# Reworked tail of the group-norm statistics and start of the scan: block split between engines, last batch's mean and variance, PE filler matmuls, final scan step's matmul order

A Trainium2 kernel in raw Bass, reviewed for correctness before it was run.

## The reference

~~~python
import numpy as np
import jax
import jax.numpy as jnp
def _softmax(x, axis=-1):
    return jax.nn.softmax(x, axis=axis)
def _gelu(x):
    return jax.nn.gelu(x, approximate=True)
def _silu(x):
    return jax.nn.silu(x)
def _sigmoid(x):
    return jax.nn.sigmoid(x)
def _layernorm(x, axis=-1, eps=1e-05):
    m = jnp.mean(x, axis=axis, keepdims=True)
    v = jnp.var(x, axis=axis, keepdims=True)
    return (x - m) / jnp.sqrt(v + eps)
def _scatter_add(tgt, idx, src, axis=0):
    return tgt.at[idx].add(src)
def _segment_sum(src, seg, n):
    return jax.ops.segment_sum(src, seg, n)
kernel_name = 'mk_conv_preact_d1_conv_nchw2048_r4_e35d4c'
def setup_inputs(seed: int=0):
    np.random.seed(seed)
    _w = jnp.asarray
    def _rec_inputs():
        import jax
        import jax.numpy as jnp
        _gk = jax.random.key(seed)
        x = -0.0004039 + 1 * jax.random.normal(jax.random.fold_in(_gk, 1), (4, 512, 32, 48), jnp.float32)
        return x
    x = _rec_inputs()
    def _L0_conv_setup():
        import jax, jax.numpy as jnp
        import numpy as np
        key = jax.random.key(seed)
        k1, k2, k3 = jax.random.split(key, 3)
        N, C, H, W = (4, 512, 32, 48)
        feature = jax.random.normal(k1, (N, C, H, W), dtype=jnp.float32)
        conv_w = jax.random.normal(k2, (C, C, 1, 9), dtype=jnp.float32) * 0.01
        conv_b = jax.random.normal(k3, (C,), dtype=jnp.float32) * 0.01
        prelu_a = jnp.asarray(0.25, dtype=jnp.float32)
        return {'feature': feature, 'conv_w': conv_w, 'conv_b': conv_b, 'prelu_a': prelu_a}
    _L0_conv_all = _L0_conv_setup()
    _L0_conv_in = {k: v for k, v in _L0_conv_all.items() if k in ('conv_w', 'conv_b', 'prelu_a')}
    del _L0_conv_all
    return {'x': x, 'L0_conv_conv_w': _L0_conv_in['conv_w'], 'L0_conv_conv_b': _L0_conv_in['conv_b'], 'L0_conv_prelu_a': _L0_conv_in['prelu_a']}
def reference(x, L0_conv_conv_w, L0_conv_conv_b, L0_conv_prelu_a):
    import jax
    import jax.numpy as jnp
    def _L0_conv_ref(feature, conv_w, conv_b, prelu_a):
        import jax, jax.numpy as jnp
        import numpy as np
        Wc = conv_w[:, :, 0, 4]
        def step(prev, x_i):
            y = jnp.einsum('oc,nch->noh', Wc, prev) + conv_b[None, :, None]
            y = jnp.where(y >= 0, y, prelu_a * y)
            cur = y + x_i
            return (cur, cur)
        x = jnp.moveaxis(feature, 3, 0)
        _, fwd_rest = jax.lax.scan(step, x[0], x[1:])
        fl = jnp.concatenate([x[0:1], fwd_rest], axis=0)
        _, bwd_rest = jax.lax.scan(step, fl[-1], fl[:-1], reverse=True)
        out = jnp.concatenate([bwd_rest, fl[-1:]], axis=0)
        return jnp.moveaxis(out, 0, 3)
    def _gn(v, G=32, eps=1e-05):
        B_, C_, H_, W_ = v.shape
        g = v.reshape(B_, G, C_ // G, H_, W_)
        m = jnp.mean(g, axis=(2, 3, 4), keepdims=True)
        s = jnp.var(g, axis=(2, 3, 4), keepdims=True)
        return ((g - m) / jnp.sqrt(s + eps)).reshape(v.shape)
    def _ln_c(v, eps=1e-06):
        m = jnp.mean(v, axis=1, keepdims=True)
        s = jnp.var(v, axis=1, keepdims=True)
        return (v - m) / jnp.sqrt(s + eps)
    def _ln_t(v, eps=1e-05):
        m = jnp.mean(v, axis=-1, keepdims=True)
        s = jnp.var(v, axis=-1, keepdims=True)
        return (v - m) / jnp.sqrt(s + eps)
    def _to_tokens(v):
        B_, C_, H_, W_ = v.shape
        return v.reshape(B_, C_, H_ * W_).transpose(0, 2, 1)
    def _from_tokens(t, like):
        B_, C_, H_, W_ = like.shape
        return t.transpose(0, 2, 1).reshape(B_, C_, H_, W_)
    x = x + _L0_conv_ref(_gn(x), L0_conv_conv_w, L0_conv_conv_b, L0_conv_prelu_a)
    return x
_drawn_inputs = setup_inputs
def setup_inputs(seed=0):
    import zlib
    import numpy as np
    out = dict(_drawn_inputs(seed))
    spreads = {}
    factors = {'L0_conv_conv_b': 8.0}
    for name, (base, spread) in spreads.items():
        noise = np.random.default_rng([zlib.crc32(name.encode()), seed]).standard_normal(out[name].shape)
        drawn = base * np.exp(spread * noise) if base else spread * noise
        out[name] = jnp.asarray(drawn.astype(out[name].dtype))
    for name, factor in factors.items():
        out[name] = (out[name] * factor).astype(out[name].dtype)
    return out
~~~

## The kernel before

This version passed the check below.

~~~python
from contextlib import ExitStack
import concourse.bass as bass
from concourse import mybir
ALU = mybir.AluOpType
ACT = mybir.ActivationFunctionType
F32 = mybir.dt.float32
P = 128
GROUP = 16
EPS = 1e-5
UNITS = [(0, 0), (0, 1), (0, 2), (0, 3), (1, 0), (1, 1), (1, 2), (2, 0), (3, 0),
         (2, 1), (3, 1), (2, 2), (3, 2), (1, 3), (2, 3), (3, 3)]
LAST_UNITS = [(0, 0), (0, 1), (1, 0), (1, 1), (2, 0), (2, 1), (3, 0), (3, 1),
              (0, 2), (1, 2), (2, 2), (3, 2), (0, 3), (1, 3), (2, 3), (3, 3)]
FIRST = [[(0, 0)], [(0, 1)],
         [(1, 0), (0, 2), (0, 3), (1, 1), (2, 0), (1, 2), (2, 1),
          (3, 0), (3, 1), (2, 2), (3, 2), (1, 3), (2, 3), (3, 3)]]
ORDER = [("part", 0), ("whole", 0), ("part", 1), ("part", 2), ("whole", 1), ("whole", 2), ("part", 3), ("whole", 3)]
PIECES = {13: [16, 32], 14: [32, 16], 15: [16, 16, 16]}
BY_ACT = {**{b: (0, 32) for b in range(0, 12, 2)}, 13: (0, 16), 14: (32, 48)}
LAST_ORDER = [(what, o) for o in range(4) for what in ("part", "whole")]
BATCHES = [(0, 0, 4), (1, 0, 4), (2, 0, 4), (3, 0, 3), (3, 3, 4)]
KEEP_UP = {(9, 0): 8, (12, 0): 2, (13, 1): 2, (14, 0): 2, (14, 1): 2}
SPREAD = [16, 16, 16, 32, 64]
EARLY = 8
CHUNK = 4
APART = 3
OWN = 3
LATER = 10
AHEAD = 2
PER_STEP = [3, 3, 3, 3, 2, 2, 2]
def scan_program(nc, x, w, par, out):
    KT, N, _, W, H = x.shape
    COLS = N * H
    FEAT = KT * COLS
    C = KT * P
    FWD = W - 1
    STEPS = 2 * FWD
    NBLK = KT * N
    BLK = W * H
    UNIT = 16
    FULL = UNIT * H
    LAST = len(BATCHES) - 1
    assert KT == 4 and N == 4 and W == 48 and FEAT == FULL
    with ExitStack() as ctx:
        def sb(name, shape):
            return ctx.enter_context(nc.sbuf_tensor(name, shape, F32))
        def sem(name):
            return ctx.enter_context(nc.semaphore(name))
        xin = sb("xin", [P, KT, N, W, H])
        state = sb("state", [P, W, KT, COLS])
        w_t = sb("w_t", [P, KT, C])
        above = sb("above", [P, 2, KT, COLS])
        below = sb("below", [P, 2, KT, COLS])
        same_group = sb("same_group", [P, P])
        params = sb("params", [P, KT + 1])
        centre = sb("centre", [P, P])
        negative = sb("negative", [P, KT + 1])
        minus_half = sb("minus_half", [P, N])
        eps = sb("eps", [P, 1])
        bstat = sb("bstat", [P, NBLK, 10, 3])
        chan = sb("chan", [P, KT, N, 2])
        dev2 = sb("dev2", [P, KT, N])
        var_eps = sb("var_eps", [P, KT, N])
        mean = sb("mean", [P, KT, N])
        rstd = sb("rstd", [P, KT, N])
        psum = ctx.enter_context(nc.psum_tensor("psum", [P, 8, FULL], F32))
        idle = psum[:, 5, 0:P]
        def spread(t, bank, at):
            k, n0, n1 = BATCHES[t]
            size = (n1 - n0) * SPREAD[t]
            return psum[:, bank, at:at + 2 * size].rearrange("p (v n r) -> p v n r", v=2, n=n1 - n0)
        def gsums(t):
            return spread(t, 7 if t == LAST else 6, 0)
        def gmean(t):
            return gsums(t)[:, 0]
        def gvar(t):
            return gsums(t)[:, 1]
        def gdev(t):
            return spread(t, 5 if t == LAST else 4, P)[:, 0]
        def pieces(b):
            return PIECES.get(b, [W])
        x_loaded = [[sem(f"x_loaded{b}_{i}") for i in range(len(pieces(b)))] for b in range(NBLK)]
        w_loaded = [sem(f"w_loaded{k}") for k in range(KT)]
        params_loaded = sem("params_loaded")
        negated = sem("negated")
        counts_step = sem("counts_step")
        counts_set = sem("counts_set")
        group_step = sem("group_step")
        group_made = sem("group_made")
        act_step = sem("act_step")
        act_stats = sem("act_stats")
        stats_done = sem("stats_done")
        chan_done = sem("chan_done")
        dev_done = sem("dev_done")
        centre_step = sem("centre_step")
        centre_made = sem("centre_made")
        dev2_done = sem("dev2_done")
        last_dev2_done = sem("last_dev2_done")
        gvar_done = sem("gvar_done")
        var_done = sem("var_done")
        last_var_done = sem("last_var_done")
        mean_kept = sem("mean_kept")
        rstd_done = sem("rstd_done")
        centred = sem("centred")
        early_done = sem("early_done")
        first_done = sem("first_done")
        norm_done = sem("norm_done")
        tile_done = sem("tile_done")
        above_done = sem("above_done")
        below_done = sem("below_done")
        part_done = sem("part_done")
        state_ready = sem("state_ready")
        out_ready = sem("out_ready")
        input_added = sem("input_added")
        early_stored = sem("early_stored")
        stored = sem("stored")
        SROW, XROW = W * FEAT, NBLK * BLK
        def reg(eng, value, low, high):
            return value if isinstance(value, int) else eng.snap(value, min_val=low, max_val=high)
        def ready(eng, ap):
            eng.lower_ap(ap)
            return ap
        def state_tile(eng, step, o):
            return bass.AP(state, reg(eng, step * FEAT + o * COLS, 0, SROW - COLS), [[SROW, P], [1, COLS]])
        def state_step(eng, step):
            return bass.AP(state, reg(eng, step * FEAT, 0, SROW - FEAT), [[SROW, P], [H, NBLK], [1, H]])
        def xin_step(eng, step):
            return bass.AP(xin, reg(eng, step * H, 0, BLK - H), [[XROW, P], [BLK, NBLK], [1, H]])
        def source(j, forward):
            return j if forward else j * -1 + STEPS
        def target(j, forward):
            return j + 1 if forward else j * -1 + (STEPS - 1)
        def loop(eng, first, last, body):
            n = (last - first) // 2
            if n > 1:
                with eng.Fori(0, n) as turn:
                    for u in range(2):
                        body(turn * 2 + (first + u), (first + u) % 2)
                first += 2 * n
            for j in range(first, last):
                body(j, j % 2)
        def units(b):
            found = []
            begin = 0
            mine = BY_ACT.get(b, (0, 0))
            for i, size in enumerate(pieces(b)):
                w0 = begin
                begin += size
                while w0 < begin:
                    by_act = w0 == mine[0] and mine[1] > 0
                    w1 = mine[1] if by_act else w0 + UNIT
                    assert w1 <= begin
                    found.append((w0, w1, i, by_act))
                    w0 = w1
            return found
        def record(b, i):
            return sum(1 if by_act else 2 for _, _, _, by_act in units(b)[:i])
        def x_part(b, w0, w1):
            return xin[:, b // N, b % N, w0:w1, :].rearrange("p w h -> p (w h)")
        act_blocks = [b for b in range(NBLK) if any(u[3] for u in units(b))]
        free = {step: state[:, W - step, :, :] for step in range(1, APART + 1)}
        block = ctx.enter_context(nc.Block())
        @block.sync
        def _(sp):
            for b in range(NBLK):
                w0 = 0
                for i, size in enumerate(pieces(b)):
                    sp.dma_start(xin[:, b // N, b % N, w0:w0 + size, :],
                                 x[b // N, b % N, :, w0:w0 + size, :]).then_inc(x_loaded[b][i], 16)
                    w0 += size
            for k in range(KT):
                sp.dma_start(w_t[:, k, :], w[k * P:(k + 1) * P, :]).then_inc(w_loaded[k], 16)
            for i in range(FWD):
                step = W - 1 - i
                sp.wait_ge(out_ready, i + 1)
                sp.dma_start(out[step], free[step] if step in free else state[:, step, :, :]).then_inc(
                    early_stored if i < APART else stored, 16)
            sp.wait_ge(state_ready, 4 * (STEPS - 1) + KT - 1)
            sp.dma_start(out[0, :, 0:KT - 1, :], state[:, 0, 0:KT - 1, :]).then_inc(stored, 16)
            sp.wait_ge(state_ready, 4 * STEPS)
            sp.dma_start(out[0, :, KT - 1, :], state[:, 0, KT - 1, :]).then_inc(stored, 16)
            sp.wait_ge(early_stored, 16 * APART)
            sp.wait_ge(stored, 16 * (FWD - APART + 2))
        @block.tensor
        def _(pe):
            def spread_over(t, values):
                k, n0, n1 = BATCHES[t]
                return values[:, k, n0:n1].unsqueeze(2).to_broadcast([P, n1 - n0, SPREAD[t]])
            def group_deviations(t):
                pe.wait_ge(chan_done, t + 1)
                nc.tensor.matmul(gdev(t), centre[:, :], spread_over(t, chan[:, :, :, 0]),
                                 start=True, stop=True).then_inc(dev_done, 1)
            def group_sums(t):
                k, n0, n1 = BATCHES[t]
                if 0 < t < LAST:
                    pe.wait_ge(var_done, t)
                both = chan[:, k, n0:n1, :].rearrange("p n v -> p v n").unsqueeze(3)
                nc.tensor.matmul(gsums(t), same_group[:, :], both.to_broadcast([P, 2, n1 - n0, SPREAD[t]]),
                                 start=True, stop=False)
            def group_variances(t):
                pe.wait_ge(*((last_dev2_done, 1) if t == LAST else (dev2_done, t + 1)))
                nc.tensor.matmul(gvar(t), same_group[:, :], spread_over(t, dev2),
                                 start=False, stop=True).then_inc(gvar_done, 1)
            def keep_up(b, i):
                pe.wait_ge(x_loaded[b][i], 16)
                with pe.Fori(0, KEEP_UP[b, i]):
                    for _ in range(2):
                        nc.tensor.matmul(idle, same_group[:, :], same_group[:, :], start=True, stop=True)
            def first_units(units):
                for k, o in units:
                    if o == 0:
                        pe.wait_ge(w_loaded[k], 16)
                        if k < KT - 1:
                            pe.wait_ge(early_done, k * (EARLY // CHUNK) + 1)
                        else:
                            pe.wait_ge(first_done, 1)
                    mm = nc.tensor.matmul(psum[:, o, 0:COLS], w_t[:, k, o * P:(o + 1) * P], state[:, 0, k, :],
                                          start=k == 0, stop=k == KT - 1)
                    if k == KT - 1:
                        mm.then_inc(tile_done, 1)
            pe.wait_ge(group_made, 1)
            pe.wait_ge(centre_made, 1)
            for t in range(2):
                group_deviations(t)
                group_sums(t)
                group_variances(t)
            keep_up(9, 0)
            group_deviations(2)
            group_sums(2)
            group_variances(2)
            for b, i in ((12, 0), (13, 1), (14, 0), (14, 1)):
                keep_up(b, i)
            group_deviations(3)
            group_sums(3)
            first_units(FIRST[0])
            group_deviations(4)
            group_variances(3)
            group_sums(4)
            first_units(FIRST[1])
            group_variances(4)
            first_units(FIRST[2])
            def slot(forward, units=UNITS):
                def body(j, par):
                    xs = [ready(pe, state_tile(pe, source(j, forward), k)) for k in range(KT)]
                    before = [reg(pe, j * 4 + (k - 3), 1, 4 * STEPS) for k in range(KT)]
                    seen = set()
                    for k, o in units:
                        if k not in seen:
                            seen.add(k)
                            pe.wait_ge(state_ready, before[k])
                        mm = nc.tensor.matmul(psum[:, 4 * par + o, 0:COLS], w_t[:, k, o * P:(o + 1) * P],
                                              xs[k], start=k == 0, stop=k == 3)
                        if k == 3:
                            mm.then_inc(tile_done, 1)
                return body
            loop(pe, 1, FWD, slot(True))
            loop(pe, FWD, STEPS - 1, slot(False))
            slot(False, LAST_UNITS)(STEPS - 1, (STEPS - 1) % 2)
        @block.scalar
        def _(act):
            act.dma_start(params[:, :], par[:, :]).then_inc(params_loaded, 16)
            act.wait_ge(counts_set, 4)
            junk = state[:, W - 2:W, :, :].rearrange("p w k c -> p (w k c)")
            def unit_stats(nth):
                b = act_blocks[nth]
                i, (w0, w1, piece, _) = next((i, u) for i, u in enumerate(units(b)) if u[3])
                rec = bstat[:, b, record(b, i), :]
                size = (w1 - w0) * H
                act.wait_ge(x_loaded[b][piece], 16)
                nc.scalar.activation(junk[:, 0:size], x_part(b, w0, w1), ACT.Identity, scale=1.0 / size,
                                     accum_out=rec[:, 1:2]).then_inc(act_step, 1)
                act.wait_ge(act_step, nth + 1)
                nc.scalar.activation(junk[:, 0:size], x_part(b, w0, w1), ACT.Square, scale=-1.0, bias=rec[:, 1:2],
                                     accum_out=rec[:, 2:3]).then_inc(act_stats, 1)
                act.wait_ge(act_stats, nth + 1)
            def group_values(t):
                k, n0, n1 = BATCHES[t]
                act.wait_ge(dev_done, t + 1)
                nc.scalar.activation(dev2[:, k, n0:n1], gdev(t)[:, :, 0], ACT.Square).then_inc(dev2_done, 1)
                act.wait_ge(gvar_done, t + 1)
                nc.scalar.activation(var_eps[:, k, n0:n1], gvar(t)[:, :, 0], ACT.Identity,
                                     bias=eps[:, 0:1]).then_inc(var_done, 1)
                nc.scalar.activation(mean[:, k, n0:n1], gmean(t)[:, :, 0], ACT.Identity).then_inc(mean_kept, 1)
            unit_stats(0)
            act.wait_ge(params_loaded, 16)
            nc.scalar.mul(negative[:, :], params[:, :], -1.0).then_inc(negated, 1)
            unit_stats(1)
            unit_stats(2)
            group_values(0)
            unit_stats(3)
            unit_stats(4)
            group_values(1)
            unit_stats(5)
            unit_stats(6)
            group_values(2)
            unit_stats(7)
            group_values(3)
            act.wait_ge(negated, 1)
            def body(j, par):
                nth = [reg(act, j * 4 + (o + 1), 1, 4 * STEPS) for o in range(KT)]
                for o in range(KT):
                    act.wait_ge(tile_done, nth[o])
                    z = psum[:, 4 * par + o, 0:COLS]
                    nc.scalar.activation(above[:, par, o, :], z, ACT.Relu, bias=params[:, o:o + 1],
                                         scale=1.0).then_inc(above_done, 1)
                    nc.scalar.activation(below[:, par, o, :], z, ACT.Relu, bias=negative[:, o:o + 1],
                                         scale=-1.0).then_inc(below_done, 1)
            loop(act, 0, STEPS, body)
        @block.vector
        def _(dve):
            def unit_stats(b, i):
                w0, w1, piece, _ = units(b)[i]
                dve.wait_ge(x_loaded[b][piece], 16)
                return nc.vector.bn_stats(bstat[:, b, record(b, i):record(b, i) + 2, :].rearrange("p r v -> p (r v)"),
                                          x_part(b, w0, w1))
            def block_stats(b):
                for i, u in enumerate(units(b)):
                    if not u[3]:
                        last = unit_stats(b, i)
                last.then_inc(stats_done, 1)
            def channel_stats(b):
                dve.wait_ge(stats_done, b + 1)
                if b in act_blocks:
                    dve.wait_ge(act_stats, act_blocks.index(b) + 1)
                used = record(b, len(units(b)))
                return nc.vector.bn_aggr(chan[:, b // N, b % N, :],
                                         bstat[:, b, 0:used, :].rearrange("p r v -> p (r v)"))
            def normalise(n, k, w0, w1):
                return nc.vector.tensor_scalar(
                    state[:, w0:w1, k, n * H:(n + 1) * H], xin[:, k, n, w0:w1, :],
                    mean[:, k, n:n + 1], rstd[:, k, n:n + 1], ALU.subtract, ALU.mult)
            dve.wait_ge(counts_set, 4)
            for b in range(NBLK - 2):
                block_stats(b)
                if b % N != 0:
                    channel_stats(b - 1)
                if b % N == N - 1:
                    channel_stats(b).then_inc(chan_done, 1)
            b = NBLK - 1
            block_stats(b - 1)
            channel_stats(b - 2)
            unit_stats(b, 0)
            unit_stats(b, 1)
            channel_stats(b - 1).then_inc(chan_done, 1)
            unit_stats(b, 2).then_inc(stats_done, 1)
            channel_stats(b).then_inc(chan_done, 1)
            k, n = KT - 1, N - 1
            dve.wait_ge(dev_done, LAST + 1)
            nc.vector.tensor_scalar(dev2[:, k, n:N], gdev(LAST)[:, :, 0], gdev(LAST)[:, :, 0], None,
                                    ALU.mult).then_inc(last_dev2_done, 1)
            dve.wait_ge(gvar_done, LAST + 1)
            nc.vector.tensor_scalar(var_eps[:, k, n:N], gvar(LAST)[:, :, 0], EPS, None,
                                    ALU.add).then_inc(last_var_done, 1)
            nc.vector.tensor_copy(mean[:, k, n:N], gmean(LAST)[:, :, 0]).then_inc(mean_kept, 1)
            dve.wait_ge(mean_kept, LAST + 1)
            dve.wait_ge(rstd_done, LAST)
            for m in range(n):
                normalise(m, k, 0, OWN)
            dve.wait_ge(rstd_done, LAST + 1)
            normalise(n, k, 0, OWN).then_inc(first_done, 1)
            def slot(forward, order=ORDER):
                def body(j, par):
                    sts = [ready(dve, state_tile(dve, target(j, forward), o)) for o in range(KT)]
                    nth = [reg(dve, j * 4 + (o + 1), 1, 4 * STEPS) for o in range(KT)]
                    def part(o):
                        dve.wait_ge(above_done, nth[o])
                        nc.vector.tensor_tensor(sts[o], above[:, par, o, :], sts[o], ALU.add).then_inc(part_done, 1)
                    def whole(o):
                        dve.wait_ge(part_done, nth[o])
                        dve.wait_ge(below_done, nth[o])
                        nc.vector.scalar_tensor_tensor(sts[o], below[:, par, o, :], negative[:, KT:KT + 1], sts[o],
                                                       ALU.mult, ALU.add).then_inc(state_ready, 1)
                    for what, o in order:
                        (part if what == "part" else whole)(o)
                return body
            later = [(n, KT - 1, OWN, EARLY) for n in range(N)]
            later += [(n, k, w0, w0 + LATER) for w0 in range(EARLY, W, LATER) for k in range(KT) for n in range(N)]
            assert (W - EARLY) % LATER == 0
            done = [AHEAD]
            for j in range(len(later)):
                if done[-1] < len(later):
                    done.append(done[-1] + (PER_STEP[j] if j < len(PER_STEP) else 2))
            beside = len(done) - 1
            def normalise_more(first, last):
                for q, (n, k, w0, w1) in enumerate(later[first:last]):
                    ins = normalise(n, k, w0, w1)
                    if first + q == N - 1 or first + q >= N and (first + q + 1 - N) % NBLK == 0:
                        ins.then_inc(norm_done, 1)
            normalise_more(0, AHEAD)
            dve.wait_ge(first_done, 1)
            dve.wait_ge(early_done, (KT - 1) * (EARLY // CHUNK))
            dve.wait_ge(negated, 1)
            for j in range(beside):
                if j + 1 == OWN:
                    assert done[j] >= N, "normalised too late"
                    dve.wait_ge(norm_done, 1)
                if j + 1 >= EARLY and (j + 1 - EARLY) % LATER == 0:
                    chunks = 1 + (j + 1 - EARLY) // LATER
                    assert done[j] >= N + chunks * NBLK, "normalised too late"
                    dve.wait_ge(norm_done, 1 + chunks)
                slot(True)(j, j % 2)
                normalise_more(done[j], done[j + 1])
            dve.wait_ge(norm_done, 1 + (len(later) - N) // NBLK)
            loop(dve, beside, FWD, slot(True))
            def add_input(step):
                place = ready(dve, state_step(dve, step))
                return nc.vector.tensor_tensor(place, place, ready(dve, xin_step(dve, step)), ALU.add)
            def slot_out(j, par):
                slot(False)(j, par)
                add_input(source(j, False)).then_inc(out_ready, 1)
            def add_apart(step):
                nc.vector.tensor_tensor(free[step].rearrange("p k (n h) -> p (k n) h", n=N), state_step(dve, step),
                                        xin_step(dve, step), ALU.add).then_inc(out_ready, 1)
            add_input(0).then_inc(input_added, 1)
            dve.wait_ge(input_added, 1)
            loop(dve, FWD, STEPS - APART, slot_out)
            dve.wait_ge(early_stored, 16 * APART)
            dve.wait_ge(state_ready, 4 * (STEPS - APART))
            add_apart(APART)
            for j in range(STEPS - APART, STEPS - 1):
                slot(False)(j, j % 2)
                dve.wait_ge(state_ready, 4 * (j + 1))
                add_apart(target(j, False))
            slot(False, LAST_ORDER)(STEPS - 1, (STEPS - 1) % 2)
        @block.gpsimd
        def _(pool):
            nc.gpsimd.memset(bstat[:, :, :, :], float(FULL)).then_inc(counts_step, 1)
            pool.wait_ge(counts_step, 1)
            nc.gpsimd.memset(bstat[:, 0:12:2, 0, 0:1], float(2 * FULL)).then_inc(counts_set, 2)
            nc.gpsimd.memset(minus_half[:, :], -0.5).then_inc(counts_set, 1)
            nc.gpsimd.memset(eps[:, :], EPS).then_inc(counts_set, 1)
            groups = same_group[:, :].rearrange("p (a b) -> p a b", b=GROUP)
            nc.gpsimd.memset(same_group[:, :], 1.0 / GROUP).then_inc(group_step, 1)
            pool.wait_ge(group_step, 1)
            nc.gpsimd.affine_select(out=groups, in_=groups, compare_op=ALU.is_ge, fill=0.0, base=0,
                                    pattern=[[-GROUP, P // GROUP], [0, GROUP]],
                                    channel_multiplier=1).then_inc(group_step, 1)
            pool.wait_ge(group_step, 2)
            nc.gpsimd.affine_select(out=groups, in_=groups, compare_op=ALU.is_ge, fill=0.0, base=GROUP - 1,
                                    pattern=[[GROUP, P // GROUP], [0, GROUP]],
                                    channel_multiplier=-1).then_inc(group_made, 1)
            pool.wait_ge(group_made, 1)
            nc.gpsimd.tensor_scalar(centre[:, :], same_group[:, :], -1.0, None, ALU.mult).then_inc(centre_step, 1)
            pool.wait_ge(centre_step, 1)
            nc.gpsimd.affine_select(out=centre[:, :], in_=centre[:, :], compare_op=ALU.not_equal,
                                    fill=1.0 - 1.0 / GROUP, base=0, pattern=[[-1, P]],
                                    channel_multiplier=1).then_inc(centre_made, 1)
            pool.wait_ge(counts_set, 4)
            def scale(t):
                k, n0, n1 = BATCHES[t]
                pool.wait_ge(*((last_var_done, 1) if t == LAST else (var_done, t + 1)))
                nc.gpsimd.tensor_tensor(rstd[:, k, n0:n1], var_eps[:, k, n0:n1], minus_half[:, n0:n1],
                                        ALU.pow).then_inc(rstd_done, 1)
            def early(values, k, w0, w1):
                return values[:, k, :].unsqueeze(1).unsqueeze(3).to_broadcast([P, w1 - w0, N, H])
            def place(k, w0, w1):
                return state[:, w0:w1, k, :].rearrange("p w (n h) -> p w n h", n=N)
            def subtract(k, w0, w1):
                nc.gpsimd.tensor_tensor(place(k, w0, w1), xin[:, k, :, w0:w1, :].rearrange("p n w h -> p w n h"),
                                        early(mean, k, w0, w1), ALU.subtract).then_inc(centred, 1)
            def multiply(k, w0, w1, nth):
                pool.wait_ge(centred, nth)
                nc.gpsimd.tensor_tensor(place(k, w0, w1), place(k, w0, w1), early(rstd, k, w0, w1),
                                        ALU.mult).then_inc(early_done, 1)
            nth = 0
            for t in range(KT - 1):
                scale(t)
                pool.wait_ge(mean_kept, t + 1)
                pool.wait_ge(rstd_done, t + 1)
                for c in range(EARLY // CHUNK):
                    subtract(t, c * CHUNK, (c + 1) * CHUNK)
                    nth += 1
                    if (t, c) == (KT - 2, EARLY // CHUNK - 1):
                        scale(LAST - 1)
                        scale(LAST)
                    multiply(t, c * CHUNK, (c + 1) * CHUNK, nth)
def kernel(**inputs):
    import numpy as np
    import concourse.bacc as bacc
    from concourse.bass_utils import run_bass_kernel_spmd
    x = np.asarray(inputs["x"])
    N, C, H, W = x.shape
    KT = C // P
    taps = np.asarray(inputs["L0_conv_conv_w"])
    bias = np.asarray(inputs["L0_conv_conv_b"]).reshape(KT, P).T
    slope = np.broadcast_to(np.asarray(inputs["L0_conv_prelu_a"]).reshape(1, 1), (P, 1))
    arrays = {
        "in_x": x.reshape(N, KT, P, H, W).transpose(1, 0, 2, 4, 3),
        "in_w": taps[:, :, 0, taps.shape[3] // 2].T,
        "in_par": np.concatenate([bias, slope], axis=1),
    }
    arrays = {name: np.ascontiguousarray(a) for name, a in arrays.items()}
    nc = bacc.Bacc("TRN2", target_bir_lowering=False, num_devices=1, dynamic_dma_scratch_size=1024)
    aps = [nc.dram_tensor(name, a.shape, mybir.dt.from_np(a.dtype), kind="ExternalInput").ap()
           for name, a in arrays.items()]
    out = nc.dram_tensor("out_y", (W, P, KT, N * H), F32, kind="ExternalOutput").ap()
    scan_program(nc, *aps, out)
    r = run_bass_kernel_spmd(nc, [arrays], core_ids=[0])
    y = r.results[0]["out_y"].reshape(W, P, KT, N, H)
    return np.ascontiguousarray(y.transpose(3, 2, 1, 4, 0).reshape(N, C, H, W))
~~~

## The change

The change shortens the path from the last input piece to the first scan step. Work on the late blocks is divided again between ScalarE and VectorE. The last batch takes its group variance about a shift that is known early, the group average of the first-piece means, so its variance no longer needs a deviation matmul on the critical path. The first scan step is released as soon as its own column is normalised, the PE filler matmuls are retuned and moved to bank 3, and the final step uses the common matmul order.

~~~diff
--- before.py
+++ after.py
@@ -8,19 +8,17 @@
 GROUP = 16
 EPS = 1e-5
 UNITS = [(0, 0), (0, 1), (0, 2), (0, 3), (1, 0), (1, 1), (1, 2), (2, 0), (3, 0),
          (2, 1), (3, 1), (2, 2), (3, 2), (1, 3), (2, 3), (3, 3)]
-LAST_UNITS = [(0, 0), (0, 1), (1, 0), (1, 1), (2, 0), (2, 1), (3, 0), (3, 1),
-              (0, 2), (1, 2), (2, 2), (3, 2), (0, 3), (1, 3), (2, 3), (3, 3)]
-FIRST = [[(0, 0)], [(0, 1)],
-         [(1, 0), (0, 2), (0, 3), (1, 1), (2, 0), (1, 2), (2, 1),
+FIRST = [[(0, 0)],
+         [(0, 1), (1, 0), (0, 2), (0, 3), (1, 1), (2, 0), (1, 2), (2, 1),
           (3, 0), (3, 1), (2, 2), (3, 2), (1, 3), (2, 3), (3, 3)]]
 ORDER = [("part", 0), ("whole", 0), ("part", 1), ("part", 2), ("whole", 1), ("whole", 2), ("part", 3), ("whole", 3)]
-PIECES = {13: [16, 32], 14: [32, 16], 15: [16, 16, 16]}
-BY_ACT = {**{b: (0, 32) for b in range(0, 12, 2)}, 13: (0, 16), 14: (32, 48)}
+PIECES = {13: [16, 32], 14: [16, 16, 16], 15: [16, 16, 16]}
+BY_ACT = {**{b: (0, 32) for b in range(0, 12, 2)}, 12: (0, 16), 14: (0, 16), 15: (0, 16)}
 LAST_ORDER = [(what, o) for o in range(4) for what in ("part", "whole")]
 BATCHES = [(0, 0, 4), (1, 0, 4), (2, 0, 4), (3, 0, 3), (3, 3, 4)]
-KEEP_UP = {(9, 0): 8, (12, 0): 2, (13, 1): 2, (14, 0): 2, (14, 1): 2}
+KEEP_UP = {(9, 0): 6, (13, 1): 3, (14, 1): 4, (15, 1): 1}
 SPREAD = [16, 16, 16, 32, 64]
 EARLY = 8
 CHUNK = 4
 APART = 3
@@ -59,13 +57,17 @@
         eps = sb("eps", [P, 1])
         bstat = sb("bstat", [P, NBLK, 10, 3])
         chan = sb("chan", [P, KT, N, 2])
         dev2 = sb("dev2", [P, KT, N])
+        shift = sb("shift", [P, 1])
+        off = sb("off", [P, 1])
+        off2 = sb("off2", [P, 1])
+        goff2 = sb("goff2", [P, 1])
         var_eps = sb("var_eps", [P, KT, N])
         mean = sb("mean", [P, KT, N])
         rstd = sb("rstd", [P, KT, N])
         psum = ctx.enter_context(nc.psum_tensor("psum", [P, 8, FULL], F32))
-        idle = psum[:, 5, 0:P]
+        idle = psum[:, 3, 0:P]
         def spread(t, bank, at):
             k, n0, n1 = BATCHES[t]
             size = (n1 - n0) * SPREAD[t]
             return psum[:, bank, at:at + 2 * size].rearrange("p (v n r) -> p v n r", v=2, n=n1 - n0)
@@ -75,9 +77,11 @@
             return gsums(t)[:, 0]
         def gvar(t):
             return gsums(t)[:, 1]
         def gdev(t):
-            return spread(t, 5 if t == LAST else 4, P)[:, 0]
+            return spread(t, 4, P)[:, 0]
+        gshift = spread(LAST, 5, 0)[:, 0]
+        goff = spread(LAST, 5, 0)[:, 1]
         def pieces(b):
             return PIECES.get(b, [W])
         x_loaded = [[sem(f"x_loaded{b}_{i}") for i in range(len(pieces(b)))] for b in range(NBLK)]
         w_loaded = [sem(f"w_loaded{k}") for k in range(KT)]
@@ -94,9 +98,14 @@
         dev_done = sem("dev_done")
         centre_step = sem("centre_step")
         centre_made = sem("centre_made")
         dev2_done = sem("dev2_done")
-        last_dev2_done = sem("last_dev2_done")
+        gshift_done = sem("gshift_done")
+        shift_kept = sem("shift_kept")
+        off_done = sem("off_done")
+        off2_done = sem("off2_done")
+        goff_done = sem("goff_done")
+        goff2_done = sem("goff2_done")
         gvar_done = sem("gvar_done")
         var_done = sem("var_done")
         last_var_done = sem("last_var_done")
         mean_kept = sem("mean_kept")
@@ -197,10 +206,26 @@
                 both = chan[:, k, n0:n1, :].rearrange("p n v -> p v n").unsqueeze(3)
                 nc.tensor.matmul(gsums(t), same_group[:, :], both.to_broadcast([P, 2, n1 - n0, SPREAD[t]]),
                                  start=True, stop=False)
             def group_variances(t):
-                pe.wait_ge(*((last_dev2_done, 1) if t == LAST else (dev2_done, t + 1)))
+                pe.wait_ge(dev2_done, t + 1)
                 nc.tensor.matmul(gvar(t), same_group[:, :], spread_over(t, dev2),
+                                 start=False, stop=True).then_inc(gvar_done, 1)
+            def last_shift():
+                pe.wait_ge(act_step, len(act_blocks))
+                first = bstat[:, NBLK - 1, 0, 1:2]
+                nc.tensor.matmul(gshift, same_group[:, :], first.unsqueeze(2).to_broadcast([P, 1, SPREAD[LAST]]),
+                                 start=True, stop=True).then_inc(gshift_done, 1)
+            def last_sums():
+                def alike(values):
+                    return values.unsqueeze(2).to_broadcast([P, 1, SPREAD[LAST]])
+                pe.wait_ge(chan_done, LAST + 1)
+                nc.tensor.matmul(gvar(LAST), same_group[:, :], spread_over(LAST, chan[:, :, :, 1]),
+                                 start=True, stop=False)
+                pe.wait_ge(off_done, 1)
+                nc.tensor.matmul(goff, same_group[:, :], alike(off[:, :]), start=True, stop=True).then_inc(goff_done, 1)
+                pe.wait_ge(off2_done, 1)
+                nc.tensor.matmul(gvar(LAST), same_group[:, :], alike(off2[:, :]),
                                  start=False, stop=True).then_inc(gvar_done, 1)
             def keep_up(b, i):
                 pe.wait_ge(x_loaded[b][i], 16)
                 with pe.Fori(0, KEEP_UP[b, i]):
@@ -227,25 +252,24 @@
             keep_up(9, 0)
             group_deviations(2)
             group_sums(2)
             group_variances(2)
-            for b, i in ((12, 0), (13, 1), (14, 0), (14, 1)):
-                keep_up(b, i)
+            keep_up(13, 1)
+            keep_up(14, 1)
             group_deviations(3)
             group_sums(3)
+            last_shift()
+            keep_up(15, 1)
+            group_variances(3)
             first_units(FIRST[0])
-            group_deviations(4)
-            group_variances(3)
-            group_sums(4)
+            last_sums()
             first_units(FIRST[1])
-            group_variances(4)
-            first_units(FIRST[2])
-            def slot(forward, units=UNITS):
+            def slot(forward):
                 def body(j, par):
                     xs = [ready(pe, state_tile(pe, source(j, forward), k)) for k in range(KT)]
                     before = [reg(pe, j * 4 + (k - 3), 1, 4 * STEPS) for k in range(KT)]
                     seen = set()
-                    for k, o in units:
+                    for k, o in UNITS:
                         if k not in seen:
                             seen.add(k)
                             pe.wait_ge(state_ready, before[k])
                         mm = nc.tensor.matmul(psum[:, 4 * par + o, 0:COLS], w_t[:, k, o * P:(o + 1) * P],
@@ -253,10 +277,9 @@
                         if k == 3:
                             mm.then_inc(tile_done, 1)
                 return body
             loop(pe, 1, FWD, slot(True))
-            loop(pe, FWD, STEPS - 1, slot(False))
-            slot(False, LAST_UNITS)(STEPS - 1, (STEPS - 1) % 2)
+            loop(pe, FWD, STEPS, slot(False))
         @block.scalar
         def _(act):
             act.dma_start(params[:, :], par[:, :]).then_inc(params_loaded, 16)
             act.wait_ge(counts_set, 4)
@@ -272,12 +295,14 @@
                 act.wait_ge(act_step, nth + 1)
                 nc.scalar.activation(junk[:, 0:size], x_part(b, w0, w1), ACT.Square, scale=-1.0, bias=rec[:, 1:2],
                                      accum_out=rec[:, 2:3]).then_inc(act_stats, 1)
                 act.wait_ge(act_stats, nth + 1)
-            def group_values(t):
+            def square_deviations(t):
                 k, n0, n1 = BATCHES[t]
                 act.wait_ge(dev_done, t + 1)
                 nc.scalar.activation(dev2[:, k, n0:n1], gdev(t)[:, :, 0], ACT.Square).then_inc(dev2_done, 1)
+            def group_values(t):
+                k, n0, n1 = BATCHES[t]
                 act.wait_ge(gvar_done, t + 1)
                 nc.scalar.activation(var_eps[:, k, n0:n1], gvar(t)[:, :, 0], ACT.Identity,
                                      bias=eps[:, 0:1]).then_inc(var_done, 1)
                 nc.scalar.activation(mean[:, k, n0:n1], gmean(t)[:, :, 0], ACT.Identity).then_inc(mean_kept, 1)
@@ -285,16 +310,23 @@
             act.wait_ge(params_loaded, 16)
             nc.scalar.mul(negative[:, :], params[:, :], -1.0).then_inc(negated, 1)
             unit_stats(1)
             unit_stats(2)
+            square_deviations(0)
             group_values(0)
             unit_stats(3)
             unit_stats(4)
+            square_deviations(1)
             group_values(1)
             unit_stats(5)
             unit_stats(6)
+            square_deviations(2)
             group_values(2)
             unit_stats(7)
+            unit_stats(8)
+            square_deviations(3)
+            act.wait_ge(gshift_done, 1)
+            nc.scalar.activation(shift[:, :], gshift[:, :, 0], ACT.Identity).then_inc(shift_kept, 1)
             group_values(3)
             act.wait_ge(negated, 1)
             def body(j, par):
                 nth = [reg(act, j * 4 + (o + 1), 1, 4 * STEPS) for o in range(KT)]
@@ -336,29 +368,38 @@
                     channel_stats(b - 1)
                 if b % N == N - 1:
                     channel_stats(b).then_inc(chan_done, 1)
             b = NBLK - 1
-            block_stats(b - 1)
+            unit_stats(b - 1, 1)
             channel_stats(b - 2)
-            unit_stats(b, 0)
+            unit_stats(b - 1, 2).then_inc(stats_done, 1)
+            channel_stats(b - 1).then_inc(chan_done, 1)
             unit_stats(b, 1)
-            channel_stats(b - 1).then_inc(chan_done, 1)
             unit_stats(b, 2).then_inc(stats_done, 1)
             channel_stats(b).then_inc(chan_done, 1)
             k, n = KT - 1, N - 1
-            dve.wait_ge(dev_done, LAST + 1)
-            nc.vector.tensor_scalar(dev2[:, k, n:N], gdev(LAST)[:, :, 0], gdev(LAST)[:, :, 0], None,
-                                    ALU.mult).then_inc(last_dev2_done, 1)
+            dve.wait_ge(shift_kept, 1)
+            dve.wait_ge(chan_done, LAST + 1)
+            nc.vector.tensor_scalar(off[:, :], chan[:, k, n:N, 0], shift[:, :], None,
+                                    ALU.subtract).then_inc(off_done, 1)
+            dve.wait_ge(off_done, 1)
+            nc.vector.tensor_scalar(off2[:, :], off[:, :], off[:, :], None, ALU.mult).then_inc(off2_done, 1)
+            dve.wait_ge(goff_done, 1)
+            nc.vector.tensor_scalar(goff2[:, :], goff[:, :, 0], goff[:, :, 0], None,
+                                    ALU.mult).then_inc(goff2_done, 1)
             dve.wait_ge(gvar_done, LAST + 1)
-            nc.vector.tensor_scalar(var_eps[:, k, n:N], gvar(LAST)[:, :, 0], EPS, None,
-                                    ALU.add).then_inc(last_var_done, 1)
-            nc.vector.tensor_copy(mean[:, k, n:N], gmean(LAST)[:, :, 0]).then_inc(mean_kept, 1)
+            dve.wait_ge(goff2_done, 1)
+            nc.vector.tensor_scalar(var_eps[:, k, n:N], gvar(LAST)[:, :, 0], goff2[:, :], EPS,
+                                    ALU.subtract, ALU.add).then_inc(last_var_done, 1)
+            nc.vector.tensor_scalar(mean[:, k, n:N], goff[:, :, 0], shift[:, :], None,
+                                    ALU.add).then_inc(mean_kept, 1)
             dve.wait_ge(mean_kept, LAST + 1)
             dve.wait_ge(rstd_done, LAST)
             for m in range(n):
                 normalise(m, k, 0, OWN)
             dve.wait_ge(rstd_done, LAST + 1)
-            normalise(n, k, 0, OWN).then_inc(first_done, 1)
+            normalise(n, k, 0, 1).then_inc(first_done, 1)
+            normalise(n, k, 1, OWN)
             def slot(forward, order=ORDER):
                 def body(j, par):
                     sts = [ready(dve, state_tile(dve, target(j, forward), o)) for o in range(KT)]
                     nth = [reg(dve, j * 4 + (o + 1), 1, 4 * STEPS) for o in range(KT)]
~~~

## The check

The check is the build for the chip, then a run in the instruction-level simulator with its race detector on. The run must end, and the outputs must be finite and agree with the reference within bounds. The ways it can end:

A. it passes
B. a data race: two accesses to the same memory (SBUF, PSUM or DRAM) that nothing orders, a PSUM bank conflict among them
C. a semaphore race: a wait that different increments can meet, or an increment or clear that is not ordered with a wait and can change what the wait sees
D. deadlock or hang: instructions wait on each other for ever, whether the build finds the cycle, the simulator stops, or the run times out
E. NaN or inf turns up in an output or on the way
F. wrong values: finite, but they differ from the reference by more than the check allows
G. a read of memory that was never written or still holds another tile's data, or an access out of bounds
H. the build refuses the kernel: no space, an operand or instruction that the hardware rules do not allow, or a check of the builder such as low-precision accumulation
I. the chip stops the program with an error

## The review, before the run

**Block statistics.** `act_blocks` becomes [0,2,4,6,8,10,12,14,15], nine entries. Blocks 12, 14 and 15 give ScalarE one 16-column unit of 512 elements. Their record 0 keeps the count 512 from the first memset, because `bstat[:, 0:12:2, 0, 0:1]` stops before block 12. Each of them uses 1+2+2 = 5 records.

`stats_done` reaches 14 after the loop, 15 at `unit_stats(b - 1, 2)` and 16 at `unit_stats(b, 2)`, which matches `b + 1` in `channel_stats`. `chan_done` reaches 3, then 4, then 5. The `act_stats` waits for blocks 12, 14 and 15 are 7, 8 and 9, and all nine increments exist.

**Last batch, order.** `last_shift` waits for `act_step` 9, the increment of the activation that writes `bstat[:, 15, 0, 1:2]`. ACT copies `gshift` after `gshift_done`. DVE forms `off` after `shift_kept` and `chan_done` 5. PE writes `goff` after `off_done`, so its write to bank 5 follows ACT's read of that bank. `off2`, `goff2` and `var_eps` each have a wait on their producer. `gvar_done` gives 4 + 1 = 5, and DVE waits for `LAST + 1`.

**PSUM.** Bank 7 opens with `start=True`, the interposed `goff` start is in bank 5, and the closing matmul then accumulates in bank 7. `goff` clears only the written-bits of `gshift`, which is finished and already read. In the Trainium skill's PSUM page a start clears bits over one bank, not data, so nothing is lost.

While batch 3 is open in bank 6, the other starts go to banks 5 and 3. `idle` in bank 3 has no reader before `tile_done`, and PE alone writes it. Step 1 rewrites banks 4–7 only after `state_ready` ≥ 1, which follows the ACT and DVE statistics reads.

Bank 6 reuse at t=3 waits for `var_done` 3, but mean(2) is read after that increment. `chan_done` 4 closes this: it needs `act_stats` 8, and `unit_stats(7)` follows `group_values(2)` on ACT.

**Deadlock.** ACT runs units 7 and 8, `square_deviations(3)`, the shift copy, then `group_values(3)`. PE runs deviations 3, sums 3, `last_shift`, the filler, then variances 3. Each wait points to earlier work. `FIRST[0]` needs only `w_loaded[0]` and `early_done` 1. Pool's `scale(LAST)` waits for `last_var_done` before its sixth `early_done`, while PE needs only 5 for k=2.

**First step.** `normalise(n, k, 0, 1).then_inc(first_done, 1)` covers column 0, all that `first_units` reads. `normalise(n, k, 1, OWN)` carries no increment, and step 0's `part(3)` reads its column 1. This deserves the least trust.

It is closed by `whole(0)`, which waits for `part_done` 1. That increment belongs to a later instruction of the same in-order engine, and `part(3)` comes after the wait. The old code relies on the same rule where only the last `bn_stats` of a block signals.

**`mean_kept`.** ACT increments it four times and DVE once. Pool waits for 1 to 3, and DVE's increment follows ACT's third through `dev2_done` 4. The wait for 5 needs all increments.

**Scan.** `FIRST` holds all 16 pairs, with each k's o=0 first. `loop(pe, FWD, STEPS, ...)` runs 23 double turns from 47, then j=93 with parity 1. `tile_done` still rises in o order, so `LAST_ORDER` on DVE still works.

**Values.** avg(var) + avg(off²) − avg(off)² is the group variance, and avg(off) + shift is the mean. Channel means scatter by about 0.025, so cancellation is negligible.

**Build.** The four new [P, 1] tensors need little space, with about 217 kB of SBUF used. There are about 63 semaphores. Shapes are [P,1] or [P,1,64], as in earlier code. DVE reads one PSUM tensor plus pointer scalars. `var_eps` mixes a pointer and an immediate, which the skill's VectorE scalar rules allow. The one-trip `Fori` for `(15, 1)` is new and looks harmless.

A 87%, B 5%, C 1%, D 2%, E 0.5%, F 1%, G 0.5%, H 2.5%, I 0.5%.

Forecast: A

## The result

The version passed the check. It also gave the right result on a Trainium2 chip.

## Why

The run ended in case A, and the chip result was also right. No runs with a part left out are shown, so the slips below are read from the code and were not run.

**Shift, bank 5.** `last_shift` waits with `pe.wait_ge(act_step, len(act_blocks))`, which is 9. The ninth `act_step` increment belongs to the activation that writes `bstat[:, 15, 0, 1:2]`, since `act_blocks` ends in block 15. ACT's read of `gshift` raises `shift_kept`, and DVE waits for it before raising `off_done`. PE waits for `off_done` before it writes `goff` into the same bank, so read and write are ordered.

The move `idle = psum[:, 3, 0:P]` belongs to this. `keep_up(15, 1)` follows `last_shift()` directly in PE order, and nothing makes it wait for `shift_kept`. Left at `psum[:, 5, 0:P]`, the filler would have overwritten `gshift` columns 0–63 while ACT could be reading them. In bank 3 only PE writes, and ACT reads the bank only after `tile_done`.

**Split accumulation, bank 7.** `gvar(LAST)` opens with `start=True, stop=False`. `goff` starts its own group in bank 5, then `gvar(LAST)` closes with `start=False`. By the Trainium skill's PSUM page, a start clears the written-bits of a whole bank on the quadrants it writes. Had `goff` been in bank 7, the closing matmul would have overwritten the averaged variances instead of adding to them.

**Reuse of bank 6 at t=3.** `pe.wait_ge(var_done, t)` does not cover ACT's later read of `gmean(2)`. The earlier wait in `group_deviations(3)` does: `chan_done` 4 needs `act_stats` 8, which `unit_stats(7)` raises, and ACT runs that after `group_values(2)`.

**Record counts.** Blocks 12, 14 and 15 give ACT 16 columns, 512 elements, which equals the `float(FULL)` left by the first memset. A 32-column share for block 12 would have needed a count of 1024, and `bstat[:, 0:12:2, 0, 0:1]` stops before block 12.

**Early release of column 0.** `first_done` now covers `normalise(n, k, 0, 1)`. The three other samples were normalised earlier on the same engine, and `first_units` reads only `state[:, 0, k, :]`. Columns 1 and 2 of sample 3 carry no increment. `part(3)` of step 0 reads column 1, but `whole(0)` first waits for `part_done` 1, from an instruction after the normalise on in-order DVE. Without some wait between them nothing explicit would order this same-engine read after write; the skill's VectorE page measured such a read as stale between two consecutive instructions, though one intervening instruction removed the fault there.

**No cycle.** On PE, `last_shift()` precedes `group_variances(3)` and `last_sums()`. ACT waits for `gshift_done` before `group_values(3)`. Placing `last_shift()` after `last_sums()` would have closed a cycle: `last_sums` needs `off_done`, which needs `shift_kept`, which needs `gshift_done`. DVE raises `last_var_done` before its wait for `early_done` 6, whose last increment Pool issues after `scale(LAST)`.

**Values.** Average variance plus average of `off` squared, minus the square of average `off`, is the group variance. `mean` adds the shift back.

**Last step.** `UNITS` still finishes its k=3 matmuls in order o=0 to 3, so ACT's counts on `tile_done` still name the right bank.

**Not settled.** Inputs have a mean near zero, so the runs do not show how much the shift is needed. No timing is shown, so any speed gain is unknown.

## On a chip

A simulator pass leaves open whether the real PSUM written-bits and the same-engine DVE hand-offs behave as modelled; the skill's PSUM page says a written-bits mistake gives wrong numbers and no error, and its VectorE page reports stale data from back-to-back instructions with no semaphore between them. Here the chip gave the right result, which supports the orderings argued from the code, but one shown result does not prove every interleaving.

## The review in hindsight

The forecast was right. The deciding step was on the unsignalled `normalise(n, k, 1, OWN)`: "It is closed by `whole(0)`, which waits for `part_done` 1." It found the later instruction whose increment carries the earlier one's completion, and noted that the old code uses the same rule for `bn_stats`. The bank 6 step was equally good, since it saw that `var_done` 3 alone is too weak and found the `chan_done` 4 path.

There are two small gaps. The review says `idle` in bank 3 "has no reader before `tile_done`", but not that the move was needed, because `keep_up(15, 1)` runs while ACT may still read `gshift` in bank 5. Its deadlock paragraph gives PE's need of `early_done` 5 but skips DVE's `dve.wait_ge(early_done, (KT - 1) * (EARLY // CHUNK))`, which needs 6. That wait is safe because DVE raises `last_var_done` earlier.

## What to carry to other kernels

When a scratch result moves into another PSUM bank, list everything else that reads or writes that bank, filler matmuls included, and check each against the write and the reads of the new result. When one accumulation group stays open across other matmuls, make sure none of their starts falls in its bank and quadrants. When a signal is moved to an earlier instruction, find for each later unsignalled write the wait that its readers pass first.
